# A change to a kernel

A Trainium2 kernel in raw Bass. Each change is traced through the code before it is run; then its result is given, and at the end why.

## The inputs

From the reference program:

~~~python
kernel_name = 'mk_adaln_d2_jaxref_r4_3f2461'
~~~

The reference program's inputs, by name, type and shape:

~~~text
L0_attn_query: float32 [8, 512, 256]
L0_attn_W_Q: float32 [16, 256, 1]
L0_attn_W_K: float32 [16, 256, 1]
L0_attn_W_V: float32 [16, 256, 64]
L0_attn_W_O: float32 [256, 64, 16]
L0_ffn_router_w: float32 [256, 4]
L0_ffn_router_b: float32 [4]
L0_ffn_w1: float32 [4, 256, 1024]
L0_ffn_w3: float32 [4, 256, 1024]
L0_ffn_w2: float32 [4, 1024, 256]
L0_c: float32 [8, 256]
L0_wmod: float32 [256, 1536]
L1_attn_w_qkvw: float32 [256, 1024]
L1_attn_w_out: float32 [256, 256]
L1_ffn_Wr: float32 [256, 8]
L1_ffn_br: float32 [8]
L1_ffn_W1: float32 [8, 256, 1024]
L1_ffn_W2: float32 [8, 1024, 256]
L1_c: float32 [8, 256]
L1_wmod: float32 [256, 1536]
~~~

## The kernel

This version passes the check below. Parts that the changes do not touch are left out, as marked.

~~~python
import math
import concourse.bass as bass
from concourse import mybir
fp32 = mybir.dt.float32
i32 = mybir.dt.int32
f16 = mybir.dt.float16
ALU = mybir.AluOpType
ACT = mybir.ActivationFunctionType
AX = mybir.AxisListType
B, S, D = 8, 512, 256
T = B * S
NT = T // 128
# ... lines 13 to 16 left out
KONST = 16
SIGNALS = """konst silu cT_ps cT modc_ps modc modr_ps modr modg gr_ps gr bn rs_v rs_a xn xT_ps v_a v_d hi lo qk_ps
# ... lines 19 to 25 stand in the diff
        self.e, self.passed = e, {}
    def wait_ge(self, sem, n):
        if self.passed.get(sem, 0) < n:
            self.passed[sem] = n
            self.e.wait_ge(sem, n)
# ... lines 31 to 38 left out
def bc(ap, axis, n):
    a = ap.unsqueeze(axis)
    shape = list(a.shape)
    shape[axis] = n
    return a.broadcast_to(shape)
def shaped(v, shape):
    if len(shape) == 1:
        return v
    names = "abcdef"[:len(shape)]
    return v.rearrange(f"p ({' '.join(names)}) -> p {' '.join(names)}", **dict(zip(names[1:], shape[1:])))
def program(nc, x_in, wqk_in, wv_in, wo_in, rw_in, rb_in, w1_in, w3_in, w2_in, c0_in, m0_in,
# ... lines 50 to 52 left out
    with ctx:
# ... lines 54 to 64 left out
        st_ow, ld_oi = slots("st_ow", 8), slots("ld_oi", 4)
        X = sb("X", [128, NT, D])
        BIG = sb("BIG", [128, BIGW])
        BIG16 = BIG[:, :].bitcast(f16)
        ident = sb("ident", [128, 128])
# ... lines 70 to 84 left out
        ps = [ctx.enter_context(nc.psum_tensor(f"ps{i}", [128, 512], fp32)) for i in range(8)]
        def view(off, *shape, dt=None, parts=128):
            n = math.prod(shape)
            words = n // 2 if dt == f16 else n
            assert off + words <= BIGW, (off, shape)
            v = BIG[0:parts, off:off + words]
            return shaped(v.bitcast(dt) if dt is not None else v, shape)
        class Area:
            def __init__(self, start):
                self.at = start
            def __call__(self, *shape, dt=None, parts=128):
                v = view(self.at, *shape, dt=dt, parts=parts)
                n = math.prod(shape)
                self.at += (n + 1) // 2 if dt == f16 else n
                return v
            def ring(self, n, *shape, dt=None):
                return [self(*shape, dt=dt) for _ in range(n)]
            def pair(self, *shape):
                return self(*shape, dt=f16), self(*shape, dt=f16)
            def pairs(self, n, *shape):
                return [self.pair(*shape) for _ in range(n)]
# ... lines 106 to 111 left out
        area = Area(22912)
# ... lines 113 to 118 left out
        area = Area(0)
# ... lines 120 to 129 left out
        area = Area(lap)
# ... lines 131 to 154 left out
        class Moe:
            def __init__(self, l, E, CH, w_rt, b_rt, gated):
# ... lines 157 to 194 left out
                self.HTT = area.ring(2, 4, 128, dt=f16)
                self.UP = area.ring(2, 1024)
                self.UPT = area.pairs(1 if l else 2, 8, 128)
                self.YO = area.ring(2, D)
                if l == 0:
                    self.st, self.hv = area.ring(2, 1024), area.pairs(2, 1024)
                area = Area(base)
                self.YI = area.ring(3, CH, 4, D)
# ... lines 203 to 210 left out
        M = [Moe(0, 4, 2, rw_in, rb_in, True), Moe(1, 8, 1, wr_in, br_in, False)]
        CV = [len(m.slabs) for m in M]
        per_layer = {n: 0 for n in SIGNALS}
        for n, total in dict(sc_ps=8, hr=2 * NT, hs_hi=NT, hs_lo=NT, hT_ps=NT, hT=NT, lg_ps=NT, rw_hi=1, rw_lo=1,
# ... lines 215 to 217 left out
                             g_ps=8, cb_a=NT, cb_m=NT, cb_x=NT, cv_hi=CV[0], cv_lo=CV[0]).items():
# ... lines 219 to 223 left out
        for l in range(2):
            NS = M[l].NS
            slot_base[l] = dict(
                hi=[0, 0, 0] if l == 0 else [16 * len(range(k, M[0].NS, 3)) for k in range(3)],
                y=[0, 0] if l == 0 else [16 * len(range(k, M[0].NS, 2)) for k in range(2)],
                yi=[0, 0, 0] if l == 0 else [32 * len(range(k, 8, 3)) for k in range(3)],
                hb=0 if l == 0 else 128, r=0 if l == 0 else 32, ew=0 if l == 0 else 512,
# ... lines 231 to 258 stand in the diff
            h0, b = 4 * (n // 4), n % 4
            return h_.rearrange("p k (h b t) -> p k h b t", h=16, b=4)[:, :, h0:h0 + 4, b, :]
        def heads_next(q):
            c, q2 = q // 8, q % 8
# ... lines 263 to 275 stand in the diff
            xv = x_in.rearrange("(t p) d -> p t d", p=128)
            def load_x(i):
                e.dma_start(X[:, 8 * i:8 * i + 8, :], xv[:, 8 * i:8 * i + 8, :]).then_inc(ld_x[i], 16)
# ... lines 279 to 283 left out
            e.dma_start(shaped(wst[:, 0:64], (2, 32)), wqk_in.rearrange("(k p) n -> p k n", p=128)).then_inc(ld_w, 16)
            e.dma_start(shaped(wst[:, 64:2112], (2, 1024)), wv_in.rearrange("(k p) n -> p k n", p=128)).then_inc(ld_w, 16)
            e.dma_start(shaped(wst[:, 2112:4160], (8, 256)), wo_in.rearrange("(k p) n -> p k n", p=128)).then_inc(ld_w, 16)
# ... lines 287 to 289 left out
            def convert_load(l, c):
                x, n, src, k, hf = M[l].slabs[c]
                st = M[0].st if l else cv_st
                if c >= 2:
                    sp.wait_ge(s["cv_lo"], at(l, "cv_lo") + c - 1)
                e.dma_start(shaped(st[c % 2], (k // 2, 2048 // k)),
                            src[:, hf * k // 2:(hf + 1) * k // 2, :]).then_inc(ld_cv[c % 2], 16)
            def convert_store(l, c):
                x, n, src, k, hf = M[l].slabs[c]
                pr = (cv_pr if l == 0 else M[0].hv)[c % 2]
                nslab = M[l].nslab
                sp.wait_ge(s["cv_lo"], at(l, "cv_lo") + c + 1)
# ... lines 302 to 313 left out
            def weights_in(l, i):
                if l and i >= 20:
                    i = i + 1 if i < 31 else 20
                n = M[l].E * M[l].span // 32
                for k in range(2):
# ... lines 319 to 324 stand in the diff
                e.dma_start(m.RWf, m.w_rt.rearrange("(k p) n -> p k n", p=128)).then_inc(ld_r, 16)
                e.dma_start(m.RB, m.b_rt.unsqueeze(0).broadcast_to([128, m.E])).then_inc(ld_r, 16)
            def rows_out(l, i):
                sp.wait_ge(s["hs_lo"], at(l, "hs_lo") + i + 1)
# ... lines 329 to 333 left out
            def rows_back(l, g):
                m = M[l]
                if g == 0:
                    for k in range(2):
                        sp.wait_ge(st_y[k], slot_base[l]["y"][k] + 16 * len(range(k, m.NS, 2)))
                if g >= 3:
                    sp.wait_ge(s["cb_x"], (NT if l else 0) + ((4 * (g - 3) + 4) // 2 if l else 4 * (g - 3) + 4))
                    if l:
                        sp.wait_ge(s["cb_y"], (4 * (g - 3) + 4) // 2)
                for c in range(m.CH):
                    e.dma_start(m.YI[g % 3][:, c], m.YTv[:, c, 4 * g:4 * g + 4, :]).then_inc(ld_yi[g % 3], 16)
            sp.wait_ge(s["rs_v"], 32)
            sp.wait_ge(s["pr_ps"], NT)
# ... lines 347 to 353 left out
            sp.wait_ge(s["rt"], rt_at[0, "yi"])
            for k in range(4):
                sp.wait_ge(st_hb[k], 128)
# ... lines 357 to 361 left out
            sp.wait_ge(s["dn_ps"], M[0].NS)
            sp.wait_ge(s["ut_lo"], 2 * M[0].NS)
            e.dma_start(awq, qkvw_in.rearrange("(k p) n -> p k n", p=128)).then_inc(ld_aw, 16)
            e.dma_start(awu, wout_in.rearrange("(k p) n -> p k n", p=128)).then_inc(ld_aw, 16)
            for i in range(NT):
                if i % 4 == 3 and i // 4 + 3 < NT // 4:
# ... lines 368 to 378 stand in the diff
                if i >= 4:
                    sp.wait_ge(s["o_lo"], i - 3)
                e.dma_start(OI[i % 4], OWv[i]).then_inc(ld_oi[i % 4], 16)
            for c in range(7):
                heads_out(c)
# ... lines 384 to 392 stand in the diff
                weights_in(1, t)
            for t in range(NT + 6):
# ... lines 395 to 402 left out
            for i in range(NT):
                if i % 4 == 3:
                    sp.wait_ge(s["cb_x"], NT + (i + 1) // 2)
                    sp.wait_ge(s["cb_y"], (i + 1) // 2)
                    e.dma_start(ov[:, i - 3:i + 1, :], X[:, i - 3:i + 1, :]).then_inc(st_o, 16)
                    if i // 4 + 3 < NT // 4:
                        rows_back(1, i // 4 + 3)
            sp.wait_ge(st_o, 16 * NT // 4)
        def tensor(e):
            pe = Lane(e)
            def mm(o, lhsT, rhs, start, stop):
                return e.matmul(o, lhsT, rhs, start=start, stop=stop, skip_group_check=True)
            pe.wait_ge(s["konst"], 2)
            pe.wait_ge(s["silu"], 1)
            for l in range(2):
                for k in range(2):
                    last = e.transpose(pT[:, l, k, :], CS[:, l, k * 128:(k + 1) * 128], ident[0:8, 0:8])
# ... lines 420 to 483 left out
            def values(i):
                for hf in range(2):
                    u = ("v", i, hf)
                    vr_free(u)
                    pe.wait_ge(s["w_lo"], 2)
                    pe.wait_ge(s["lo"], i + 1)
                    for k in range(2):
                        for p, (a, w) in enumerate(HALVES):
                            m = mm(ps[4 + vr_no[u] % 2][:, :], (hTh, hTl)[a][:, k, i * 128:(i + 1) * 128],
                                   Wv[w][:, k, hf * 512:hf * 512 + 512], k == 0 and p == 0, k == 1 and p == 2)
                    m.then_inc(s["V_ps"], 1)
# ... lines 495 to 497 left out
            for j in range(2):
                pe.wait_ge(s["ck_lo"], j + 1)
                for m2 in range(2):
                    s4 = cks[:, m2, j].rearrange("p (b c) n -> p b c n", c=4)
# ... lines 502 to 693 left out
            def norm_tick(bh, t):
                for k, n in steps(16, N_DEPTH[bh], t):
                    what = N_STAGE[bh].get(k)
                    g = 16 * bh + n
                    if what == "project":
# ... lines 699 to 715 stand in the diff
                else:
                    pe.wait_ge(s["n_lop"], 4 * (h // 4) + 4)
                for k in range(2):
                    for p, (a, w) in enumerate(HALVES):
# ... lines 720 to 747 stand in the diff
                if i % 4 == 3 and i // 4 + 3 < 8:
                    gate_back(0, i // 4 + 3)
                if 16 <= i:
# ... lines 751 to 767 stand in the diff
                        n = i + i // 4 + 1
                        if i % 4 == 0:
                            qb_free(n - 1)
                            gate(1, 0, ps[(1, 3)[(n - 1) % 2]], i // 4).then_inc(s["gt_ps"], 1)
                        qb_free(n)
                        pe.wait_ge(s["aw_lo"], 2)
                        pe.wait_ge(s["oT"], i + 1)
                        for kk in range(2):
                            for p, (a, w) in enumerate(HALVES):
                                m = mm(ps[(1, 3)[n % 2]][:, 0:256], OIT[i % 2][:, 2 * a + kk, :], Wu[w][:, kk, :],
                                       kk == 0 and p == 0, kk == 1 and p == 2)
                        m.then_inc(s["pd_ps"], 1)
                    if k == 3:
                        pe.wait_ge(s["o_lo"], i + 1)
# ... lines 782 to 788 stand in the diff
                        m.then_inc(s["oT_ps"], 1)
# ... lines 790 to 805 stand in the diff
            for t in range(NT + 6):
                if 12 + t < NT + 7:
                    tail_tick(12 + t)
# ... lines 809 to 816 left out
        def vector(e):
            dve = Lane(e)
            def tt(o, a, b, op):
                return e.tensor_tensor(o, a, b, op)
            def stats(n, i):
# ... lines 822 to 824 left out
                e.bn_stats(bnst[:, r, :], X[:, i, :]).then_inc(s["bn"], 1)
                dve.wait_ge(s["bn"], 2 * n + 1)
                e.bn_aggr(stat[:, i, :], bnst[:, r, :]).then_inc(s["bn"], 1)
                if n % 4 == 3:
                    g = n // 4
                    dve.wait_ge(s["bn"], 2 * n + 2)
                    e.tensor_scalar(rstd[:, i - 3:i + 1], stat[:, i - 3:i + 1, 1], 1e-5, None, ALU.add).then_inc(s["rs_v"], 1)
                    dve.wait_ge(s["rs_a"], g + 1)
                    e.reciprocal(rstd[:, i - 3:i + 1], rstd[:, i - 3:i + 1]).then_inc(s["rs_v"], 1)
            def xnorm(dst, i):
                return e.tensor_scalar(dst, X[:, i, :], stat[:, i, 0:1], rstd[:, i:i + 1], ALU.subtract, ALU.mult)
# ... lines 836 to 840 left out
            def mod_columns(l):
# ... lines 842 to 844 left out
                e.tensor_scalar(modT[:, l, 2:4, :], modT[:, l, 2:4, :], 1.0, None, ALU.add).then_inc(s["modc"], 1)
# ... lines 846 to 966 left out
            def pre_tick(l, t):
                m_ = M[l]
                for k, i in steps(NT, 7, t):
# ... lines 970 to 980 left out
                    h, sc = m_.HR[i % 4], ps[4 + b % 2]
# ... lines 982 to 1129 left out
            def experts(l):
                m_ = M[l]
                NS = m_.NS
                def gated(j, hf):
                    if m_.gated:
# ... lines 1135 to 1138 left out
                        tt(us, us, ps[idx % 4][:, :], ALU.mult).then_inc(s["um"], 1)
                def up_lo(j):
                    ut = m_.UPT[j % len(m_.UPT)]
                    for q in range(2):
                        dve.wait_ge(s["ut_hi"], at(l, "ut_hi") + 2 * j + q + 1)
                        tt(ut[1][:, 4 * q:4 * q + 4, :], ps[6 + (2 + 3 * j + q) % 2][:, :].rearrange("p (j n) -> p j n", j=4),
                           ut[0][:, 4 * q:4 * q + 4, :], ALU.subtract).then_inc(s["ut_lo"], 1)
# ... lines 1146 to 1154 left out
            def combine(l, i):
# ... lines 1156 to 1159 left out
                if m_.CH == 2:
                    e.scalar_tensor_tensor(out=y, in0=y4[:, 1, i % 4, :], scalar=m_.GV[1][:, i:i + 1], in1=y,
                                           op0=ALU.mult, op1=ALU.add).then_inc(s["cb_s"], 1)
                    dve.wait_ge(s["cb_s"], i + 1)
                dve.wait_ge(s["g_ps"], at(l, "g_ps") + i // 4 + 1)
                tt(y, y, gk[:, 0:256], ALU.mult).then_inc(s["cb_m"], 1)
                if l and i % 2 == 0:
                    dve.wait_ge(s["cb_m"], NT + i + 1)
                    tt(X[:, i, :], X[:, i, :], y, ALU.add).then_inc(s["cb_y"], 1)
# ... lines 1169 to 1172 left out
            def norm_tick(bh, t):
                for k, n in steps(16, N_DEPTH[bh], t):
# ... lines 1175 to 1181 stand in the diff
                        i = norm_tile(bh, n)
                        ring = xnr[bh]
                        dve.wait_ge(s["rs_v"], 32 + 2 * (i // 4) + 2)
# ... lines 1185 to 1233 stand in the diff
                if i:
                    dve.wait_ge(s["cb_x"], i)
                    stats(2 * NT + i - 1, i - 1)
                if i >= 16:
                    norm_tick(0, i - 16)
            for t in range(17, 24):
# ... lines 1240 to 1260 stand in the diff
                        if i % 2:
                            dve.wait_ge(s["wx_d"], i // 2 + 1)
                        else:
                            dve.wait_ge(s["wx"], i // 2 + 1)
                        stats(3 * NT + i, i)
                    if k == 6:
                        n = i + i // 4 + 1
                        dve.wait_ge(s["pd_ps"], i + 1)
                        dve.wait_ge(s["gs"], i // 4 + 1)
                        if i >= 2:
                            if i % 2:
                                dve.wait_ge(s["wx_d"], i // 2)
                            else:
                                dve.wait_ge(s["wx"], i // 2)
                        tt(YG1[i % 2], ps[(1, 3)[n % 2]][:, 0:256], GS[i // 4 % 2], ALU.mult).then_inc(s["wy"], 1)
# ... lines 1276 to 1287 stand in the diff
                pre_tick(1, t)
            routing(1)
# ... lines 1290 to 1293 left out
        def scalar(e):
            act = Lane(e)
            def copy(o, i):
                return e.activation(o, i, ACT.Copy)
# ... lines 1298 to 1304 left out
            def weight_hi(n):
                pair, a, b = weights0[n]
                act.wait_ge(ld_w, 48)
                copy(pair[0].rearrange(FLAT), wst[:, a:b]).then_inc(s["w_hi"], 1)
            for t in range(A_TICKS):
# ... lines 1310 to 1313 left out
                for k, n in steps(NT, 9, t):
                    if k == 4:
# ... lines 1316 to 1319 left out
                        copy(hTh[:, :, n * 128:(n + 1) * 128], vr0[n % 5]).then_inc(s["hi"], 1)
# ... lines 1321 to 1451 left out
            def combine(l, i):
# ... lines 1453 to 1456 left out
                e.activation(y, y, ACT.Copy, scale=m_.GV[0][:, i:i + 1]).then_inc(s["cb_a"], 1)
# ... lines 1458 to 1461 left out
            def norm_tick(bh, t):
                for k, n in steps(16, N_DEPTH[bh], t):
                    what = N_STAGE[bh].get(k)
                    g = 16 * bh + n
                    ring = vr1[bh]
                    v = ring[n % len(ring)]
                    if what == "project":
                        project(0, n)
                    if what == "fourth":
                        act.wait_ge(s["n_v"], 2 * g + 2)
                        if bh:
                            act.wait_ge(s["pj_ps"], 48 + 4 * (n // 4) + 4)
                        copy(place1(HFh, n), v.rearrange("p k (h t) -> p k h t", h=4)).then_inc(s["n_hi"], 1)
                    if what == "third":
                        b = norm_tile(bh, n) // 4
                        act.wait_ge(s["n_xT"], g + 1)
                        act.wait_ge(s["modc"], 4)
                        if n >= len(ring):
                            if bh:
                                act.wait_ge(s["n_lod"], n + 1 - len(ring))
# ... lines 1482 to 1505 stand in the diff
            for i in range(NT + 1):
                if i < NT:
# ... lines 1508 to 1510 left out
                if i >= 16:
                    norm_tick(0, i - 16)
            for t in range(17, 24):
# ... lines 1514 to 1529 stand in the diff
                        root(24 + i // 4, i)
                    if k == 5 and i % 4 == 0:
                        b = i // 4
                        act.wait_ge(s["gt_ps"], b + 1)
                        if b >= 2:
                            act.wait_ge(s["wy"], 4 * (b - 2) + 4)
                        copy(GS[b % 2], ps[(1, 3)[(i + b) % 2]][:, 0:256]).then_inc(s["gs"], 1)
                    if k == 4:
                        act.wait_ge(s["oT_ps"], i + 1)
                        if i >= 2:
                            act.wait_ge(s["pd_ps"], i - 1)
                        copy(OIT[i % 2], bank16(2)).then_inc(s["oT"], 1)
                    if k == 2:
                        act.wait_ge(ld_oi[i % 4], 16 * (i // 4 + 1))
                        if i >= 2:
                            act.wait_ge(s["oT_ps"], i - 1)
# ... lines 1546 to 1552 stand in the diff
                pre_tick(1, t)
            routing(1)
# ... lines 1555 to 1557 left out
        def gpsimd(e):
# ... lines 1559 to 1564 left out
            def tt(o, a, b, op):
                return e.tensor_tensor(o, a, b, op)
            e.memset(ident[:, :], 0.0).then_inc(k, 1)
            pool.wait_ge(k, 1)
            affine(ident[:, :], ALU.not_equal, 1.0, 0, [[-1, 128]], 1).then_inc(k, 1)
# ... lines 1570 to 1580 left out
            e.tensor_copy(ident16[:, :], ident[:, :]).then_inc(k, 1)
# ... lines 1582 to 1584 left out
            for t in range(A_TICKS):
                for st, n in steps(NT, 9, t):
                    if st == 6:
                        pool.wait_ge(s["hi"], n + 1)
                        cut = slice(n * 128, (n + 1) * 128)
                        tt(hTl[:, :, cut], vr0[n % 5], hTh[:, :, cut], ALU.subtract).then_inc(s["lo"], 1)
# ... lines 1591 to 1615 left out
            def routing(l):
# ... lines 1617 to 1622 left out
                for c in range(m_.CH):
                    for g in range(4):
# ... lines 1625 to 1627 left out
                        tt(a1[:, :, 0, :], a1[:, :, 0, :], bc(tile_no[:, c, 8 * g:8 * g + 8], 2, NS), ALU.mult).then_inc(s["a1_p"], 1)
# ... lines 1629 to 1652 left out
            def combine(l, i):
                y = M[l].YI[i // 4 % 3][:, 0, i % 4, :]
                if l == 0 or i % 2:
                    pool.wait_ge(s["cb_m"], at(l, "cb_m") + i + 1)
                    tt(X[:, i, :], X[:, i, :], y, ALU.add).then_inc(s["cb_x"], 1)
# ... lines 1658 to 1662 left out
            def norm_tick(t):
                for st, n in steps(16, N_DEPTH[0], t):
                    if N_STAGE[0].get(st) == "fifth":
                        pool.wait_ge(s["n_hi"], n + 1)
                        tt(place1(HFl, n), vr1[0][n % 3].rearrange("p k (h t) -> p k h t", h=4), place1(HFh, n), ALU.subtract).then_inc(s["n_lop"], 1)
            def products(q):
# ... lines 1669 to 1685 stand in the diff
                if i >= 16:
# ... lines 1687 to 1702 stand in the diff
                        pool.wait_ge(s["wy"], i + 1)
                        tt(X[:, i, :], X[:, i, :], YG1[i % 2], ALU.add).then_inc(s["wx"], 1)
                    if st == 2:
                        pool.wait_ge(s["o_hi"], i + 1)
# ... lines 1707 to 1713 stand in the diff
                pre_tick(1, t)
            routing(1)
# ... lines 1716 to 1724 left out
def lay_out(i, np):
    a = {k: np.ascontiguousarray(v) for k, v in i.items()}
    return {
        "x": a["L0_attn_query"].reshape(T, D),
        "wqk": np.ascontiguousarray(np.concatenate([a["L0_attn_W_Q"][:, :, 0], a["L0_attn_W_K"][:, :, 0]]).T),
        "wv": np.ascontiguousarray(a["L0_attn_W_V"].transpose(1, 0, 2).reshape(D, 1024)),
        "wo": np.ascontiguousarray(a["L0_attn_W_O"].transpose(2, 1, 0).reshape(1024, D)),
# ... lines 1732 to 1738 left out
def kernel(**inputs):
# ... lines 1740 to 1745 left out
    out = nc.dram_tensor("out_0", (T, D), fp32, kind="ExternalOutput").ap()
# ... lines 1747 to 1749 left out
~~~

## The check

Each version is built for the chip and then run in the instruction-level simulator with its race detector on. The run must end, and the outputs must be finite and agree with the reference within bounds. A version can fail by a data race, a semaphore race, a deadlock, NaN or inf, wrong values, a read of memory that it has not written, or a refusal by the build. The simulator fills memory that was never written with NaN and refuses most reads of bytes that still belong to an earlier tile. The race detector takes semaphore waits and drains, with what follows from them, as order. Queue order serves between TensorE's matmuls and transposes, except in the row-tile case below; on another engine it does not order a compute instruction's write after an earlier compute instruction's read, whatever the distance. It also counts as data races, when nothing orders them, two engines on one PSUM bank and 32-partition quadrant, reads included; two matmuls from different row tiles of one tiling mode into one bank and quadrant; and two Pool instructions in which different Q7 cores both read or both write the same 16 partitions, the cores being counted from each operand's start partition. A wait on an engine's compute instruction covers its earlier compute instructions. Most reads of SBUF or PSUM bytes last written under another tensor's name are refused, padding included.

## Change 1, to the kernel above

~~~diff
--- before.py
+++ after.py
@@ -19,7 +19,7 @@
 w_hi w_lo th ck_hi ck_lo kc_ps dn V_ps kvf kv_hi kv_lo cum cum_b rd hd hdT_ps ht_hi ht_lo pr_ps yg cv_hi cv_lo
 sc_ps hr hs_hi hs_lo hT_ps hT lg_ps rw_hi rw_lo rt rt_a rt_p rt_ps it a1_p mp_ps
 tn_ps hTc up_ps su um uT_ps ut_hi ut_lo dn_ps y g_ps cb_a cb_s cb_m cb_x cb_y
-aw_hi aw_lo n_xn n_xT n_v n_hi n_lop n_lod pj_ps qk pm pm_d s_ps sm df et vm vm_p vr tot_ps fin
+aw_hi aw_lo n_xn n_xT n_v n_hi n_lop n_lod pj_ps qk rl_ps qt seld pm pm_d s_ps sm mx_ps e_ps e_sb vm vm_p vr rcp fin
 o_hi o_lo oT_ps oT gt_ps gs pd_ps wy wx wx_d""".split()
 class Lane:
     def __init__(self, e):
@@ -231,28 +231,35 @@
                 cv=0 if l == 0 else 16 * (CV[0] // 2), sv=0 if l == 0 else 32 * (CV[0] // 2))
         area = Area(0)
         HFh, HFl = area.pair(2, 2048)
-        QK = area.ring(2, 16, 256)
-        PB = area.ring(3, 2, 16, 64)
+        KQ = area(16, 128)
+        VW = area.ring(3, 16, 128)
+        PB = area.ring(3, 4, 2, 256)
         Wq, Wu = area.pair(2, 1024), area.pair(2, 256)
+        YG1 = [view(area.at + 256 * n, D) for n in range(2)]
         xnr, vr1 = area.ring(3, D), area.ring(3, 2, 128)
         SM = area.ring(4, 2, 16)
-        RS = area(16, 16)
-        awq = PB[0].rearrange('p q k f -> p (q k f)').rearrange('p (a b) -> p a b', a=2)
-        awu = PB[1].rearrange('p q k f -> p (q k f)')[:, 0:512].rearrange('p (a b) -> p a b', a=2)
+        negid, seld = area(128), area(32)
+        awq = PB[0].rearrange('p b r f -> p (b r f)').rearrange('p (a b) -> p a b', a=2)
+        awu = PB[1].rearrange('p b r f -> p (b r f)')[:, 0:512].rearrange('p (a b) -> p a b', a=2)
         assert area.at <= 4 * 3 * 2048
-        PV = area(2, 1024)
-        ET = area.ring(2, 16, 16, 16)
-        DF = area.ring(2, 2, 16, 16)
-        OB = area.ring(2, 16, 64)
+        PV = area.ring(2, 2, 16, 5, 16)
+        OB = area.ring(2, 16, 16, 5)
+        QT = area.ring(2, 4, 2, 16, 16)
+        OF = [area(16, 64), view(35968, 16, 64)]
+        assert area.at <= 35968
+        area = Area(36992)
         xnr = [xnr, xnr + [view(area.at + 256 * n, D) for n in range(4)]]
-        vr1 = [vr1, vr1 + [view(area.at + 256 * n, 2, 128) for n in range(4, 11)]]
+        vr1 = [vr1, vr1 + [view(area.at + 256 * n, 2, 128) for n in range(4, 10)]]
         OI, OIP, OIT = area.ring(4, D), area.ring(2, 2, D, dt=f16), area.ring(2, 4, 128, dt=f16)
-        YG1, GS = area.ring(2, D), area.ring(2, D)
+        GS = area.ring(2, D)
+        EB = (5, 7)
         OW = dram("OW", [T * 4, 64])
         OWv = OW.rearrange("(t p r) f -> t p (r f)", p=128, r=4)
         N_DEPTH = (9, 10)
         N_STAGE = ({0: "first", 1: "second", 2: "third", 3: "fourth", 4: "fifth", 8: "project"},
-                   {0: "first", 2: "second", 4: "third", 5: "fourth", 9: "fifth"})
+                   {0: "first", 2: "second", 3: "third", 5: "fourth", 9: "fifth"})
+        def n_bank(g):
+            return 6 if g >= 16 else 6 + g % 2
         def norm_tile(bh, n):
             return 16 * bh + 4 * (n % 4) + n // 4
         def place1(h_, n):
@@ -263,13 +270,17 @@
             if c == 7:
                 return range(0)
             if c == 3:
-                return range(4 * (q2 - 2), 4 * (q2 - 2) + 4) if 2 <= q2 < 6 else range(0)
-            return range(3 * (q2 - 1), 3 * (q2 - 1) + 3 + (q2 == 5)) if 1 <= q2 < 6 else range(0)
+                return {3: range(0, 4), 4: range(4, 10), 5: range(10, 16)}.get(q2, range(0))
+            return range(3 * q2, min(3 * q2 + 3, 16)) if q2 < 6 else range(0)
         NQ = 64
         def pm_by(q):
-            return ("d", "d") if q == 0 else ("d", "p") if q == 1 else ("p", "p")
+            return ("d", "p") if q < 2 else ("p", "p")
         pm_p = [sum(pm_by(r).count("p") for r in range(q + 1)) for q in range(NQ)]
         pm_v = [sum(pm_by(r).count("d") for r in range(q + 1)) for q in range(NQ)]
+        def vm_cut(q):
+            return 8 if q < 61 else 0
+        vm_n = [sum(2 if vm_cut(r) else 1 for r in range(q + 1)) for q in range(NQ)]
+        N_FIRST, N_LAST = 20, 27
         ov = out.rearrange("(t p) d -> p t d", p=128)
         def sync(e):
             sp = Lane(e)
@@ -319,6 +330,8 @@
                     sp.wait_ge(st_cv[k], slot_base[l]["sv"] + 32 * (CV[l] // 2))
                 if l and i == 20:
                     sp.wait_ge(s["pd_ps"], NT)
+                    sp.wait_ge(s["wx"], NT // 2)
+                    sp.wait_ge(s["wx_d"], NT // 2)
                 e.dma_start(BIG16[:, i * n:(i + 1) * n], WD[l][:, i * n:(i + 1) * n]).then_inc(ld_ew, 16)
             def router_in(l):
                 m = M[l]
@@ -368,11 +381,11 @@
                     rows_back(0, i // 4 + 3)
             def heads_out(c):
                 bh, ci = c // 4, c % 4
-                sp.wait_ge(s["fin"], 3 * c + 3)
+                sp.wait_ge(s["fin"], 2 * c + 2)
                 for b in range(4):
                     r0 = (ci * 8 + bh * 4 + b) * 512
                     e.dma_start(OW[r0:r0 + 512, :].rearrange("(h t) f -> t h f", t=32),
-                                OB[c % 2][32 * b:32 * b + 32, :, :]).then_inc(st_ow[c], 16)
+                                OF[c % 2][32 * b:32 * b + 32, :, :]).then_inc(st_ow[c], 16)
             def out_in(i):
                 c = 4 * ((i % 8) // 4) + i // 8
                 sp.wait_ge(st_ow[c], 64)
@@ -384,9 +397,9 @@
             for t in range(6):
                 out_in(t)
             heads_out(7)
-            sp.wait_ge(s["fin"], 24)
-            sp.wait_ge(s["tot_ps"], 8)
-            sp.wait_ge(s["et"], 64)
+            sp.wait_ge(s["fin"], 16)
+            sp.wait_ge(s["vr"], NQ)
+            sp.wait_ge(s["mx_ps"], NQ)
             router_in(1)
             for t in range(6):
                 out_in(6 + t)
@@ -699,17 +712,25 @@
                         project(0, n)
                     if what == "second":
                         pe.wait_ge(s["n_xn"], g + 1)
-                        if g >= 2:
+                        if bh:
+                            pe.wait_ge(s["n_v"], 2 * g)
+                        elif g >= 2:
                             pe.wait_ge(s["n_v"], 2 * g - 2)
                         for kk in range(2):
                             xn = xnr[bh][n % len(xnr[bh])]
-                            m = e.transpose(ps[6 + g % 2][:, kk * 128:(kk + 1) * 128], xn[:, kk * 128:(kk + 1) * 128], ident[:, :])
+                            m = e.transpose(ps[n_bank(g)][:, kk * 128:(kk + 1) * 128], xn[:, kk * 128:(kk + 1) * 128], ident[:, :])
                         m.then_inc(s["n_xT"], 1)
+            def pj_free(n):
+                if n >= 2:
+                    c, h = (n - 2) // 20, (n - 2) % 20
+                    if h < 16:
+                        pe.wait_ge(s["qk"], 2 * (16 * c + h) + 2)
+                    else:
+                        pe.wait_ge(s["qt"], 4 * c + h - 15)
             def project(c, h):
-                n = 16 * c + h
                 bh, ci = c // 4, c % 4
-                if n >= 2:
-                    pe.wait_ge(s["qk"], n - 1)
+                n = 20 * c + h
+                pj_free(n)
                 pe.wait_ge(s["aw_lo"], 1)
                 if bh:
                     pe.wait_ge(s["n_lod"], 4 * (h // 4) + 4)
@@ -720,28 +741,35 @@
                         m = mm(ps[n % 2][:, 0:256], (HFh, HFl)[a][:, k, 128 * h:128 * h + 128], Wq[w][:, k, 256 * ci:256 * ci + 256],
                                k == 0 and p == 0, k == 1 and p == 2)
                 m.then_inc(s["pj_ps"], 1)
+            def turn_qk(c):
+                pe.wait_ge(s["qk"], 32 * c + 32)
+                src = KQ.rearrange("p h (s f d) -> p d s h f", s=2, d=4)
+                for b in range(4):
+                    n = 20 * c + 16 + b
+                    pj_free(n)
+                    for d in range(4):
+                        m = mm(shaped(ps[n % 2][32 * d:32 * d + 32, :], (2, 16, 16)), ident[32 * b:32 * b + 32, 32 * b:32 * b + 32],
+                               src[32 * b:32 * b + 32, d], True, True)
+                    m.then_inc(s["rl_ps"], 1)
             def scores(q):
                 if q >= NQ:
                     return
                 if pm_by(q).count("d"):
                     pe.wait_ge(s["pm_d"], pm_v[q])
-                if pm_by(q).count("p"):
-                    pe.wait_ge(s["pm"], pm_p[q])
+                pe.wait_ge(s["pm"], pm_p[q])
                 if q >= 3:
-                    pe.wait_ge(s["df"], q - 2)
+                    pe.wait_ge(s["e_sb"], q - 2)
                 else:
                     pe.wait_ge(s["cb_m"], NT)
-                pv = PB[q % 3].rearrange("p q k (f d) -> p (q k f) d", d=4)
-                for d in range(4):
-                    m = mm(ps[2 + q % 3][:, :], ident[:, :], pv[:, :, d], d == 0, d == 3)
+                    pe.wait_ge(s["seld"], 4)
+                for b in range(4):
+                    m = mm(ps[2 + q % 3][32 * b:32 * b + 32, :], seld, PB[q % 3][:, b].rearrange("p r f -> p (r f)"), True, False)
                 m.then_inc(s["s_ps"], 1)
-            def totals(c):
-                pe.wait_ge(s["et"], 8 * c + 8)
-                if c:
-                    pe.wait_ge(s["fin"], 3 * c - 2)
-                for k in range(16):
-                    m = mm(ps[5][:, 0:256], ident[:, :], ET[c % 2][:, k].rearrange("p q f -> p (q f)"), k == 0, k == 15)
-                m.then_inc(s["tot_ps"], 1)
+            def less_max(q):
+                if q >= NQ:
+                    return
+                pe.wait_ge(s["sm"], q + 1)
+                mm(shaped(ps[2 + q % 3][:, :], (2, 16, 16)), negid, bc(SM[q % 4], 2, 16), False, True).then_inc(s["mx_ps"], 1)
             for g in range(3):
                 gate_back(0, g)
             for i in range(NT + 1):
@@ -751,17 +779,20 @@
                     norm_tick(0, i - 16)
             for t in range(17, 24):
                 norm_tick(0, t)
+            turn_qk(0)
             scores(0)
             scores(1)
+            less_max(0)
             for q in range(NQ):
+                less_max(q + 1)
                 scores(q + 2)
                 for h in heads_next(q):
                     project(q // 8 + 1, h)
-                if 22 <= q < 32:
+                if N_FIRST <= q < N_LAST:
                     for n in range(4):
-                        norm_tick(1, 4 * (q - 22) + n)
-                if q % 8 == 7:
-                    totals(q // 8)
+                        norm_tick(1, 4 * (q - N_FIRST) + n)
+                if q % 8 == 5 and q < 56:
+                    turn_qk(q // 8 + 1)
             def tail_tick(t):
                 for k, i in steps(NT, 8, t):
                     if k == 5:
@@ -782,7 +813,7 @@
                         if i:
                             pe.wait_ge(s["oT"], i)
                         else:
-                            pe.wait_ge(s["df"], NQ)
+                            pe.wait_ge(s["e_sb"], NQ)
                         flat = OIP[i % 2].rearrange(FLAT)
                         for kk in range(4):
                             m = e.transpose(bank16(2)[:, kk, :], flat[:, kk * 128:(kk + 1) * 128], ident16[:, :])
@@ -790,16 +821,17 @@
             def qb_free(n):
                 n -= 2
                 if n < 0:
-                    pe.wait_ge(s["df"], NQ)
-                    pe.wait_ge(s["qk"], 128)
+                    pe.wait_ge(s["e_sb"], NQ)
+                    pe.wait_ge(s["qk"], 256)
+                    pe.wait_ge(s["qt"], 32)
                 elif n % 5 == 0:
                     pe.wait_ge(s["gs"], n // 5 + 1)
                 else:
                     pe.wait_ge(s["wy"], n - n // 5)
             for t in range(6):
                 tail_tick(t)
-            pe.wait_ge(s["et"], NQ)
-            pe.wait_ge(s["fin"], 24)
+            pe.wait_ge(s["vr"], NQ)
+            pe.wait_ge(s["fin"], 16)
             scale_rows(1, 0)
             for t in range(6, 12):
                 tail_tick(t)
@@ -1175,7 +1207,7 @@
                     what = N_STAGE[bh].get(k)
                     g = 16 * bh + n
                     if what == "fifth" and bh:
-                        v, r = vr1[1][n % 10], n
+                        v = vr1[1][n % len(vr1[1])]
                         dve.wait_ge(s["n_hi"], g + 1)
                         tt(place1(HFl, n), v.rearrange("p k (h t) -> p k h t", h=4), place1(HFh, n), ALU.subtract).then_inc(s["n_lod"], 1)
                     if what == "first":
@@ -1185,49 +1217,42 @@
                         if n >= len(ring):
                             dve.wait_ge(s["n_xT"], g + 1 - len(ring))
                         xnorm(ring[n % len(ring)], i).then_inc(s["n_xn"], 1)
-            def products(q, half):
-                c, q2 = q // 8, q % 8
-                dve.wait_ge(s["qk"], 16 * c + 16)
+            def products(q, r):
+                dve.wait_ge(s["qt"], 4)
                 dve.wait_ge(s["aw_lo"], 2)
-                qk = QK[c % 2]
-                tt(PB[q % 3][:, half], bc(qk[:, 2 * q2 + half, 0:64], 1, 16), qk[:, :, 64:128], ALU.mult).then_inc(s["pm_d"], 1)
-            def soft(q):
+                tt(PB[q][:, :, r].rearrange("p b (k f) -> p b k f", k=16),
+                   bc(QT[0][:, :, 0, 2 * q + r, :], 2, 16), QT[0][:, :, 1], ALU.mult).then_inc(s["pm_d"], 1)
+            def top(q):
                 if q >= NQ:
                     return
-                s4 = ps[2 + q % 3][:, :].rearrange("p (q k f) -> p q k f", q=2, k=16)
                 dve.wait_ge(s["s_ps"], q + 1)
                 if q >= 4:
-                    dve.wait_ge(s["df"], q - 3)
-                e.tensor_reduce(SM[q % 4], s4.rearrange("p q k f -> p q f k"), AX.X, ALU.max).then_inc(s["sm"], 1)
-                dve.wait_ge(s["sm"], q + 1)
+                    dve.wait_ge(s["mx_ps"], q - 3)
+                e.tensor_reduce(SM[q % 4], shaped(ps[2 + q % 3][:, :], (2, 16, 16)).rearrange("p r k f -> p r f k"),
+                                AX.X, ALU.max).then_inc(s["sm"], 1)
+            def values(q, r):
+                n = 16 if r == 0 else vm_cut(q)
+                if not n:
+                    return
+                dve.wait_ge(s["e_ps"], q + 1)
                 if q >= 2:
-                    dve.wait_ge(s["et"], q - 1)
-                tt(DF[q % 2], s4, bc(SM[q % 4], 2, 16), ALU.subtract).then_inc(s["df"], 1)
-            def values(q):
+                    dve.wait_ge(s["vr"], q - 1)
+                et = shaped(ps[EB[q % 2]][:, :], (2, 16, 16))[:, r].rearrange("p k f -> p f k")
+                v = VW[q // 8 % 3][:, :, 0:64].rearrange("p k (f d) -> p f d k", d=4)
+                tt(PV[q % 2][:, r, 0:n, 0:4, :], bc(et[:, 0:n], 2, 4), v[:, 0:n], ALU.mult).then_inc(s["vm"], 1)
+            def sums(q):
+                if q < 0:
+                    return
                 c, q2 = q // 8, q % 8
-                et, qk, ob = ET[c % 2], QK[c % 2], OB[c % 2]
-                dve.wait_ge(s["et"], q + 1)
-                if q:
-                    dve.wait_ge(s["vr"], q)
-                for r in range(2 if q < 61 else 1):
-                    tt(PV[:, r].rearrange("p (f d k) -> p f d k", f=16, d=4), bc(et[:, :, 2 * q2 + r, :].rearrange("p k f -> p f k"), 2, 4),
-                       qk[:, :, 128:192].rearrange("p k (f d) -> p f d k", d=4), ALU.mult).then_inc(s["vm"], 1)
-                dve.wait_ge(s["vm"], 2 * q + 2 if q < 61 else 122 + (q - 60))
-                if q >= 61:
-                    dve.wait_ge(s["vm_p"], q - 60)
+                dve.wait_ge(s["vm"], vm_n[q])
+                dve.wait_ge(s["vm_p"], q + 1)
+                dve.wait_ge(s["e_sb"], q + 1)
                 if q2 == 0 and c >= 2:
-                    dve.wait_ge(st_ow[c - 2], 64)
-                e.tensor_reduce(ob[:, 2 * q2:2 * q2 + 2, :], PV.rearrange("p q (n k) -> p (q n) k", k=16), AX.X, ALU.add).then_inc(s["vr"], 1)
-            def finish(c):
-                ob, qk = OB[c % 2], QK[c % 2]
-                dve.wait_ge(s["tot_ps"], c + 1)
-                e.reciprocal(RS.rearrange("p q f -> p (q f)"), ps[5][:, 0:256]).then_inc(s["fin"], 1)
-                dve.wait_ge(s["fin"], 3 * c + 1)
-                dve.wait_ge(s["vr"], 8 * c + 8)
-                o4 = ob.rearrange("p q (f d) -> p q f d", d=4)
-                tt(o4, o4, bc(RS, 3, 4), ALU.mult).then_inc(s["fin"], 1)
-                dve.wait_ge(s["fin"], 3 * c + 2)
-                tt(ob, ob, qk[:, :, 192:256], ALU.mult).then_inc(s["fin"], 1)
+                    dve.wait_ge(s["fin"], 2 * (c - 2) + 1)
+                e.tensor_reduce(OB[c % 2][:, 2 * q2:2 * q2 + 2], PV[q % 2], AX.X, ALU.add).then_inc(s["vr"], 1)
+                if q2 == 7:
+                    dve.wait_ge(s["vr"], q + 1)
+                    e.reciprocal(OB[c % 2][:, :, :, 4], OB[c % 2][:, :, :, 4]).then_inc(s["rcp"], 1)
             for i in range(NT + 1):
                 if i < NT:
                     combine(0, i)
@@ -1240,21 +1265,24 @@
                 norm_tick(0, t)
             dve.wait_ge(s["cb_x"], NT)
             products(0, 0)
-            products(0, 1)
             products(1, 0)
-            soft(0)
+            top(0)
             for q in range(NQ):
-                if 22 <= q < 32:
-                    norm_tick(1, 4 * (q - 22))
-                soft(q + 1)
-                if 22 <= q < 32:
-                    norm_tick(1, 4 * (q - 22) + 1)
-                    norm_tick(1, 4 * (q - 22) + 2)
-                values(q)
-                if 22 <= q < 32:
-                    norm_tick(1, 4 * (q - 22) + 3)
-                if q % 8 == 0 and q:
-                    finish(q // 8 - 1)
+                busy = N_FIRST <= q < N_LAST
+                t = 4 * (q - N_FIRST)
+                if busy:
+                    norm_tick(1, t)
+                top(q + 1)
+                if busy:
+                    norm_tick(1, t + 1)
+                values(q, 0)
+                if busy:
+                    norm_tick(1, t + 2)
+                values(q, 1)
+                if busy:
+                    norm_tick(1, t + 3)
+                sums(q - 1)
+            sums(NQ - 1)
             def tail_tick(t):
                 for k, i in steps(NT, 8, t):
                     if k == 7:
@@ -1276,12 +1304,9 @@
                         if i % 2:
                             dve.wait_ge(s["wy"], i + 1)
                             tt(X[:, i, :], X[:, i, :], YG1[i % 2], ALU.add).then_inc(s["wx_d"], 1)
-            for t in range(6):
+            for t in range(12):
                 tail_tick(t)
-            finish(7)
-            for t in range(6, 12):
-                tail_tick(t)
-            dve.wait_ge(s["et"], NQ)
+            dve.wait_ge(s["fin"], 16)
             for t in range(NT + 6):
                 if 12 + t < NT + 7:
                     tail_tick(12 + t)
@@ -1482,24 +1507,34 @@
                             else:
                                 act.wait_ge(s["n_lop"], n + 1 - len(ring))
                         for kk in range(2):
-                            e.activation(v[:, kk, :], ps[6 + g % 2][:, kk * 128:(kk + 1) * 128], ACT.Identity,
+                            e.activation(v[:, kk, :], ps[n_bank(g)][:, kk * 128:(kk + 1) * 128], ACT.Identity,
                                          bias=modT[:, 1, kk, b:b + 1], scale=modT[:, 1, 2 + kk, b:b + 1]).then_inc(s["n_v"], 1)
             def project(c, h):
-                n = 16 * c + h
-                act.wait_ge(s["pj_ps"], n + 1)
-                if c >= 2:
-                    act.wait_ge(s["fin"], 3 * (c - 2) + 3)
-                copy(QK[c % 2][:, h, :], ps[n % 2][:, 0:256]).then_inc(s["qk"], 1)
-            def soft(q):
+                n = 20 * c + h
+                act.wait_ge(s["pj_ps"], 16 * c + h + 1)
+                if c:
+                    act.wait_ge(s["rl_ps"], 4 * c)
+                if c >= 3:
+                    act.wait_ge(s["fin"], 2 * (c - 3) + 2)
+                copy(KQ[:, h, :], ps[n % 2][:, 0:128]).then_inc(s["qk"], 1)
+                copy(VW[c % 3][:, h, :], ps[n % 2][:, 128:256]).then_inc(s["qk"], 1)
+            def turn_qk(c):
+                for b in range(4):
+                    act.wait_ge(s["rl_ps"], 4 * c + b + 1)
+                    if c >= 2:
+                        act.wait_ge(s["pm"], pm_p[8 * (c - 2) + 7])
+                    copy(QT[c % 2][:, b].rearrange("p s h f -> p (s h f)"), ps[(20 * c + 16 + b) % 2][:, :]).then_inc(s["qt"], 1)
+            def powers(q):
                 if q >= NQ:
                     return
-                c, q2 = q // 8, q % 8
-                act.wait_ge(s["df"], q + 1)
-                if q2 == 0 and c >= 2:
-                    act.wait_ge(s["tot_ps"], c - 1)
-                    act.wait_ge(s["vr"], 8 * (c - 2) + 8)
-                e.activation(ET[c % 2][:, :, 2 * q2:2 * q2 + 2, :].rearrange("p k q f -> p q k f"), DF[q % 2],
-                             ACT.Exp, scale=0.5).then_inc(s["et"], 1)
+                act.wait_ge(s["mx_ps"], q + 1)
+                if q >= 2:
+                    act.wait_ge(s["vm"], vm_n[q - 2])
+                    act.wait_ge(s["vr"], q - 1)
+                sc = ps[2 + q % 3][:, :]
+                e.activation(ps[EB[q % 2]][:, :], sc, ACT.Exp, scale=0.5).then_inc(s["e_ps"], 1)
+                e.activation(PV[q % 2][:, :, :, 4, :].rearrange("p r f k -> p r k f"), shaped(sc, (2, 16, 16)),
+                             ACT.Exp, scale=0.5).then_inc(s["e_sb"], 1)
             act.wait_ge(ld_aw, 32)
             copy(Wq[0].rearrange(FLAT), awq.rearrange(FLAT)).then_inc(s["aw_hi"], 1)
             copy(Wu[0].rearrange(FLAT), awu.rearrange(FLAT)).then_inc(s["aw_hi"], 1)
@@ -1514,16 +1549,17 @@
                 norm_tick(0, t)
             act.wait_ge(s["cb_x"], NT)
             act.wait_ge(s["cb_m"], NT)
-            soft(0)
+            turn_qk(0)
+            powers(0)
             for q in range(NQ):
+                powers(q + 1)
                 for h in heads_next(q):
                     project(q // 8 + 1, h)
-                if 22 <= q < 32:
-                    norm_tick(1, 4 * (q - 22))
-                soft(q + 1)
-                if 22 <= q < 32:
-                    for n in range(1, 4):
-                        norm_tick(1, 4 * (q - 22) + n)
+                if N_FIRST <= q < N_LAST:
+                    for n in range(4):
+                        norm_tick(1, 4 * (q - N_FIRST) + n)
+                if q % 8 == 5 and q < 56:
+                    turn_qk(q // 8 + 1)
             def tail_tick(t):
                 for k, i in steps(NT, 8, t):
                     if k == 7 and i % 4 == 3:
@@ -1546,7 +1582,7 @@
                         copy(OIP[i % 2][:, 0, :], OI[i % 4]).then_inc(s["o_hi"], 1)
             for t in range(12):
                 tail_tick(t)
-            act.wait_ge(s["fin"], 24)
+            act.wait_ge(s["fin"], 16)
             for t in range(NT + 6):
                 if 12 + t < NT + 7:
                     tail_tick(12 + t)
@@ -1669,17 +1705,40 @@
                 if q >= NQ:
                     return
                 c, q2 = q // 8, q % 8
-                qk = QK[c % 2]
+                qt = QT[c % 2]
                 for r in range(2):
                     if pm_by(q)[r] == "p":
-                        pool.wait_ge(s["qk"], 16 * c + 16)
+                        pool.wait_ge(s["qt"], 4 * c + 4)
                         if q >= 3:
                             pool.wait_ge(s["s_ps"], q - 2)
-                        tt(PB[q % 3][:, r], bc(qk[:, 2 * q2 + r, 0:64], 1, 16), qk[:, :, 64:128], ALU.mult).then_inc(s["pm"], 1)
+                        tt(PB[q % 3][:, :, r].rearrange("p b (k f) -> p b k f", k=16), bc(qt[:, :, 0, 2 * q2 + r, :], 2, 16),
+                           qt[:, :, 1], ALU.mult).then_inc(s["pm"], 1)
+            def values(q):
+                n = vm_cut(q)
+                pool.wait_ge(s["e_sb"], q + 1)
+                if q >= 2:
+                    pool.wait_ge(s["vr"], q - 1)
+                v = VW[q // 8 % 3][:, :, 0:64].rearrange("p k (f d) -> p f d k", d=4)
+                tt(PV[q % 2][:, 1, n:16, 0:4, :], bc(PV[q % 2][:, 1, n:16, 4, :], 2, 4), v[:, n:16], ALU.mult).then_inc(s["vm_p"], 1)
+            def finish(c, what):
+                o = OF[c % 2].rearrange("p q (f d) -> p q f d", d=4)
+                if what == "divide":
+                    pool.wait_ge(s["rcp"], c + 1)
+                    if c >= 2:
+                        pool.wait_ge(st_ow[c - 2], 64)
+                    tt(o, OB[c % 2][:, :, :, 0:4], bc(OB[c % 2][:, :, :, 4], 3, 4), ALU.mult).then_inc(s["fin"], 1)
+                else:
+                    pool.wait_ge(s["fin"], 2 * c + 1)
+                    tt(OF[c % 2], OF[c % 2], VW[c % 3][:, :, 64:128], ALU.mult).then_inc(s["fin"], 1)
             pool.wait_ge(s["aw_hi"], 1)
             tt(Wq[1].rearrange(FLAT), awq.rearrange(FLAT), Wq[0].rearrange(FLAT), ALU.subtract).then_inc(s["aw_lo"], 1)
             pool.wait_ge(s["aw_hi"], 2)
             tt(Wu[1].rearrange(FLAT), awu.rearrange(FLAT), Wu[0].rearrange(FLAT), ALU.subtract).then_inc(s["aw_lo"], 1)
+            e.tensor_scalar(negid, ident[:, :], -1.0, None, ALU.mult).then_inc(s["seld"], 1)
+            tt(seld, ident[:, 0:32], ident[:, 32:64], ALU.add).then_inc(s["seld"], 1)
+            for d in (2, 3):
+                pool.wait_ge(s["seld"], d)
+                tt(seld, seld, ident[:, 32 * d:32 * d + 32], ALU.add).then_inc(s["seld"], 1)
             for i in range(NT + 1):
                 if i < NT:
                     combine(0, i)
@@ -1687,16 +1746,18 @@
                     norm_tick(i - 16)
             for t in range(17, 24):
                 norm_tick(t)
+            pool.wait_ge(s["cb_x"], NT)
+            products(0)
             products(1)
             for q in range(NQ):
                 products(q + 2)
-                if q >= 61:
-                    c, q2 = q // 8, q % 8
-                    pool.wait_ge(s["et"], q + 1)
-                    pool.wait_ge(s["vr"], q)
-                    tt(PV[:, 1].rearrange("p (f d k) -> p f d k", f=16, d=4),
-                       bc(ET[c % 2][:, :, 2 * q2 + 1, :].rearrange("p k f -> p f k"), 2, 4),
-                       QK[c % 2][:, :, 128:192].rearrange("p k (f d) -> p f d k", d=4), ALU.mult).then_inc(s["vm_p"], 1)
+                values(q)
+                if q % 8 == 1 and q > 8:
+                    finish(q // 8 - 1, "divide")
+                if q % 8 == 2 and q > 8:
+                    finish(q // 8 - 1, "weigh")
+            finish(7, "divide")
+            finish(7, "weigh")
             def tail_tick(t):
                 for st, i in steps(NT, 8, t):
                     if st == 6 and i % 2 == 0:
@@ -1707,7 +1768,7 @@
                         tt(OIP[i % 2][:, 1, :], OI[i % 4], OIP[i % 2][:, 0, :], ALU.subtract).then_inc(s["o_lo"], 1)
             for t in range(12):
                 tail_tick(t)
-            pool.wait_ge(s["fin"], 24)
+            pool.wait_ge(s["fin"], 16)
             for t in range(NT + 6):
                 if 12 + t < NT + 7:
                     tail_tick(12 + t)
~~~

### Trace

1. Hunks in order.
   - Signals: `df`, `et`, `tot_ps` leave; `rl_ps qt seld mx_ps e_ps e_sb rcp` arrive.
   - Layout: QK becomes KQ + VW(3). PB is reshaped. negid, seld, QT and OF are new; PV and OB are rebuilt; YG1 lies over xnr. EB is banks 5 and 7; n_bank is 6 for bh=1.
   - Schedule: heads_next, pm_by, vm_cut and the norm window 20..26.
   - sync: slice 20 also waits wx and wx_d; heads_out reads OF; router waits change.
   - PE: pj_free, turn_qk, scores through seld, less_max.
   - DVE: products, top, values, sums. ACT: two project copies, turn_qk, powers. Pool: values, finish, seld and negid.
   - Tail waits are renamed on each engine.

2. Space, in words.
   - HF pair 4096, KQ to 6144, VW to 12288, PB to 18432, Wq to 20480, Wu to 20992, xnr to 21760, vr1 to 22528, SM to 22656, negid to 22784, seld to 22816. The limit is 24576.
   - PV 5120 to 27936, OB to 30496, QT to 34592, OF[0] to 35616 (assert 35968 holds). OF[1] is 35968..36992.
   - OI to 38016, OIP to 38528, OIT to 39040, GS to 39552; vr1 of bh=1 also ends at 39552. The old end was 39296. BIGW and the M areas are in omitted lines, so the last 256 words stay unproved.

3. Does the transpose put the right data in QT? `src[32*b:..., d]` with ident 32x32 gives row 32d+t = KQ[32b+t, h, s, f, d]. `products` multiplies per b, and seld[p,t]=1 for p%32==t sums the four d into row 32b+t. This is the old score at the old partition. seld counts are negid 1, first add 2, then 3 and 4; PE waits 4. Values agree.

4. Row tiles in one bank: b=0..3 use banks 0,1,0,1. For b=2, n-2=20c+16, so `qt >= 4c+1` is waited; b=3 waits 4c+2. The next chunk's project h=0 waits 4c+3. Within one b the four matmuls share a row tile and hit four quadrants. The Trainium skill's PSUM page clears has_written per bank and quadrant, so each start=True is harmless to the others.

5. Accumulation in scores: four start=True matmuls, one per quadrant, then less_max with start=False over all columns, whose bits are set. DVE `top` reads between, after s_ps; PE resumes after `sm >= q+1`; ACT reads after mx_ps. Bank reuse: scores(3) waits e_sb 1, which is powers(0). SM reuse at q=4 waits mx_ps 1. No pair shares a bank unordered.

6. Banks 5 and 7: powers(2) waits vm_n[0]=2 and vr 1; powers(63) waits vm_n[61]. vm_n is 2 per q to q=60 and 1 after, as vm_cut is 0 and r=1 returns. Could powers(1) hit bank 7 while the bh=0 norm reads it? Those are ACT reads followed by an ACT write, and queue order does not serve. PE waited qk 32, later ACT instructions, before mx_ps 2, which ACT waits on.

7. PV: row 4 from ACT; r=0 all by DVE; r=1 f 0..7 DVE and 8..15 Pool; from q=61 Pool writes 0..15. sums waits vm_n, vm_p, e_sb. Every word is written. PV reuse waits vr q-1 on ACT, DVE and Pool. Reduce input free shape is (2,16,5,16), four dims; the tensor_tensor operands have three. Legal by the 4-D tensor layout.

8. finish: divide at q=9..57 waits rcp c+1; weigh one trip later; c=7 at the end; fin totals 16. heads_out waits 2c+2. OB reuse at sums(16) waits fin 1. VW reuse in project(3) waits fin 2, and divide's rcp covers the DVE values reads. OF reuse waits st_ow.

9. PB over awq/awu: Pool reads awu, then writes PB[1][:, :, 1], words 256..511 of which overlap it. The same queue gives no order, but `pool.wait_ge(s["seld"], 2)` waits a later Pool instruction and covers the read. DVE waits aw_lo 2.

10. Counts: qk is 2*16*8=256, qt 32, pj_ps 16c+h+1. KQ rewrite waits rl_ps 4c. QT rewrite waits pm_p[8(c-2)+7]; DVE reads of QT[0] reach ACT through PE.

11. Deadlock, iteration q: ACT powers(q+1) needs mx_ps q+2 (PE's first act at q) and vr q (end of DVE q). DVE q needs s_ps q+2 (PE q-1), e_ps q+1 (ACT q-1), vm_p q (Pool q-1). At q=5, turn_qk(1) waits qk 64 from ACT q=5, which is reachable. Pool products(8) at q=6 waits qt 8, made at q=5.

12. Norm window: 28 ticks against the 25 needed. DVE fifth at tick n+9 needs ACT fourth at n+5, exactly one iteration earlier, so DVE never waits on ACT ticks behind its own sums. PE second waits n_v 2g, made at the same ACT tick from the previous PE transpose; no ring forms. ACT ring 9 needs n_lod n-8, DVE tick n. Fourth needs pj_ps up to 64, done by q=21. project(4,*) starts at q=27, after the last fifth at q=26. vr1 index n%9 agrees on both sides.

13. Tail: YG1 spans 20992..21504. M1 weights appear to be 32 slices of 1024 words, so slice 20 is 20480..21504; its DMA now waits pd_ps, wx 16 and wx_d 16, the totals of even and odd tiles. Other slices end at 32768 and follow fin 16, vr and mx_ps; OF lies above. The place of that slice against rows_out is omitted; the last wx_d comes slightly later than pd_ps NT, a small hang risk not visible here.

14. Bank handover: tail banks 1 and 3 wait e_sb, qk 256, qt 32; scale_rows waits vr NQ and fin 16, so banks 5 and 7 are idle.

15. No printed line yields a fault. The riskiest new access is the Pool write of PB[1] over awu, closed by the seld wait; the unproved remainder is the 39552 end of the scratch area. The forecast is a pass.

Verdict before the run: it passes the check (chance of passing: 77 in 100).

### Result

The version passed the check. It also gave the right result on a Trainium2 chip.

## Why change 1 passed

A near version deadlocked:

~~~text
DeadlockException: Deadlock detected!
simulate(): machine quiescent with 14 timeline(s) still parked — deadlock:
  Core 0: ACT waits for PE, PE waits for ACT.
  Core 0: ACT is stuck at I-9340 (EventSemaphore, just before kernel.py:1535): mx_ps (Sem192) is 22 and must be >= 23. PE I-32653 (Matmult, kernel.py:427) would add 1, but comes 2 instructions after I-32650, where PE is stuck; 41 more instructions would add to it.
  Core 0: PE is stuck at I-32650 (Matmult, kernel.py:721): n_v (Sem179) is 32 and must be >= 34. ACT I-9347 (Activation, kernel.py:1510) would add 1, but comes 5 instructions after I-9340, where ACT is stuck; 31 more instructions would add to it.
[cut]
~~~

From that version to this one:

~~~diff
--- before.py
+++ after.py
@@ -258,5 +258,5 @@
         N_DEPTH = (9, 10)
         N_STAGE = ({0: "first", 1: "second", 2: "third", 3: "fourth", 4: "fifth", 8: "project"},
-                   {0: "first", 2: "second", 4: "third", 5: "fourth", 9: "fifth"})
+                   {0: "first", 2: "second", 3: "third", 5: "fourth", 9: "fifth"})
         def n_bank(g):
             return 6 if g >= 16 else 6 + g % 2
~~~

The place where the near version broke is the second normalisation pass (bh 1). `n_bank` gives it the single bank 6, so PE's "second" stage now waits `pe.wait_ge(s["n_v"], 2 * g)` where the kernel before waited `2 * g - 2`.

For g=17 (n=1) that transpose falls at tick 3, the last tick of q=20, and needs n_v 34, made by ACT's "third" of n=0. With `4: "third"` that activation sits at tick 4, in q=21. There ACT first runs `powers(22)`, which waits mx_ps 23. PE adds it in `less_max(22)`, its first act of q=21, behind the stuck transpose. The near run's message shows exactly this ring: n_v 32 against 34, mx_ps 22 against 23.

`3: "third"` puts ACT's "third" of n at tick n+3, the tick of PE's "second" of n+1. Both always fall in the same q. From PE, ACT's `powers(q + 1)` then needs only `less_max(q + 1)`, which PE issues before the ticks of q; its vm and vr waits are on DVE. "third" itself needs n_xT from PE's tick n+2.

The deciding rule, that an engine stuck at a wait issues nothing behind it, rests on the message, which counts the instructions behind each stuck one. The order comes from the printed loops.

The trace in hindsight. The forecast was right. Step 12 decided it: PE's second "waits n_v 2g, made at the same ACT tick", which is tick n+3 for ACT's "third" of n and for PE's "second" of n+1. It did not work through the n=1 case that hung the near version, and step 11 supplied the order of `powers` and `less_max` around it. The layout sums, qk 256, qt 32, fin 16 and the 25 ticks recount the same. Step 13's slice size was a guess from unprinted `span`, and its YG1 cover rested on it. Step 2 left the 39552 end open. The pass, and the right result on the chip, settle both the space doubt and the small hang risk for this version.

To carry over. When a change cuts two PSUM banks to one and tightens a wait by one tile in a software pipeline, place producer and consumer ticks into outer iterations, and check that no tick needs one which the other engine issues only after its next iteration's leading wait.
